# A change to a kernel

A Trainium2 kernel in raw Bass. Each change is traced through the code before it is run; then its result is given, and at the end why.

## The inputs

From the reference program:

~~~python
kernel_name = 'mk_macaron_d1_jaxref_r8_6d3c77'
~~~

The reference program's inputs, by name, type and shape:

~~~text
L0_attn_x: float32 [16, 256, 128]
L0_attn_ln_w: float32 [128]
L0_attn_ln_b: float32 [128]
L0_attn_w_q: float32 [128, 128]
L0_attn_w_kv: float32 [128, 256]
L0_attn_w_o: float32 [128, 128]
L0_attn_theta: float32 []
L0_ffn_router_w: float32 [64, 128]
L0_ffn_correction_bias: float32 [64]
L0_ffn_up_w: float32 [64, 128, 64]
L0_ffn_down_w: float32 [64, 64, 128]
L0_ffn_shared_up_w: float32 [128, 256]
L0_ffn_shared_down_w: float32 [256, 128]
~~~

## The kernel

This version passes the check below. Parts that the changes do not touch are left out, as marked.

~~~python
from contextlib import ExitStack
import concourse.bass as bass
import numpy as np
from concourse import mybir
F32 = mybir.dt.float32
F32R = mybir.dt.float32r
I32 = mybir.dt.int32
ALU = mybir.AluOpType
ACT = mybir.ActivationFunctionType
AX_X = mybir.AxisListType.X
P = 128
D = 128
TOKENS = 4096
TILE = 512
SUB = TILE // P
TILES = TOKENS // TILE
E = 64
I_MOE = 64
G = 8
GE = E // G
TOPK_GROUP = 4
SCALE = 2.5
I_SHARED = 256
RC = E * I_MOE // P
# ... lines 25 to 30 stand in the diff
BATCHES = TOKENS // T
BS = T // P
HEADS = 16
HD = 8
ND = 5
NF = ND + 1
VW = D + HEADS
EXT = 12
NEG = -3.0e38
# ... lines 40 to 43 left out
def bc(ap, axis, shape):
    return ap.unsqueeze(axis).to_broadcast(shape)
# ... lines 46 to 48 left out
    def done(self, instruction):
        self.n += 1
        instruction.then_inc(self.sem, 1)
        self.eng.wait_ge(self.sem, self.n)
# ... lines 53 to 56 left out
class Step:
    def __init__(self, h, u):
        self.h, self.u, self.n = h, u, 2 * h + u
    def next(self):
        return Step(self.h, 1) if self.u == 0 else Step(self.h + 1, 0)
    def prev(self):
        return Step(self.h, 0) if self.u == 1 else Step(self.h - 1, 1)
# ... lines 64 to 76 stand in the diff
    x2 = nc.dram_tensor("x_after_attn", (TOKENS, D), F32).ap()
    with ExitStack() as ctx:
        def sb(name, shape, dt=F32):
            return ctx.enter_context(nc.sbuf_tensor(name, shape, dt))
        def sem(name):
            return ctx.enter_context(nc.semaphore(name))
        banks = ctx.enter_context(nc.psum_tensor("banks", [P, 8, 512], F32))
        bank = [banks[:, i] for i in range(8)]
        up_hi = sb("up_hi", [P, NC, P], F32R)
        up_lo = sb("up_lo", [P, NC, P], F32R)
        down_hi = sb("down_hi", [P, NC, P], F32R)
        down_lo = sb("down_lo", [P, NC, P], F32R)
        up_raw = sb("up_raw", [P, NC, P])
        down_raw = sb("down_raw", [P, NC, P])
        sel = sb("sel", [P, E, I_MOE], F32R)
        rw = sb("rw", [P, E])
        biasB = sb("biasB", [P, E])
        ident = sb("ident", [P, P])
        ident2 = sb("ident2", [P, E])
        lower = sb("lower", [P, G, G])
# ... lines 97 to 105 left out
        xt = sb("xt", [P, 2, SUB, D])
        xo = sb("xo", [P, 2, SUB, D])
        stats = sb("stats", [P, SUB, 6])
        mv = sb("mv", [P, SUB, 2])
        small = sb("small", [P, 8, SUB])
        xn = sb("xn", [P, SUB, D])
        xTf = sb("xTf", [P, TILE])
        xT_hi = sb("xT_hi", [P, 2, TILE], F32R)
        xT_lo = sb("xT_lo", [P, 2, TILE], F32R)
        cT = sb("cT", [P, 2, TILE], F32R)
        scores = sb("scores", [P, SUB, E])
        sfc = sb("sfc", [P, SUB * G, GE])
        hi1 = sb("hi1", [P, SUB * G, 4])
        lo1 = sb("lo1", [P, SUB * G, 4])
        hi2 = sb("hi2", [P, SUB * G, 2])
# ... lines 121 to 133 stand in the diff
        cuts = [work[:, k * TILE:(k + 1) * TILE] for k in range(2 * NR + NG)]
        r, sq, g = cuts[0:NR], cuts[NR:2 * NR], cuts[2 * NR:]
        g_hi = sb("g_hi", [P, NG, TILE], F32R)
        g_lo = sb("g_lo", [P, NG, TILE], F32R)
        acc = xn[:].rearrange("p s d -> p (s d)")
        tabs = sb("tabs", [P, 4, T])
# ... lines 140 to 150 left out
        pair = ("u s d", dict(u=2, s=BS, d=D))
        xa, xr, xs, hn, hT, q_parts, qr, k_parts = room(down_raw[:].rearrange("p c d -> p (c d)"), [
            pair, pair, pair, pair, ("u t", dict(u=2, t=T)), ("w t", dict(w=2, t=T)), ("u t", dict(u=2, t=T)),
            ("s w d", dict(s=BS, w=2, d=D))])
        qf, at, atT = room(up_raw[:].rearrange("p c d -> p (c d)"), [("u f t", dict(u=2, f=NF, t=T)), pair, ("u t", dict(u=2, t=T))])
        a_stats = sb("a_stats", [P, BS, 6])
        a_mv = sb("a_mv", [P, BS, 2])
        a_small = sb("a_small", [P, 8, BS])
        kf, va, k_ext = room(work, [
            ("u s f d", dict(u=2, s=BS, f=NF, d=D)), ("u s w", dict(u=2, s=BS, w=VW)),
            ("s h e", dict(s=BS, h=HEADS, e=EXT))])
        rmat = trig[:].rearrange("p k a t -> p (k a t)")[:, 0:2 * (NF + 1) * VW]\
            .rearrange("p (u f w) -> p u f w", u=2, f=NF + 1)
        rz = sb("rz", [P, BS, HEADS])
        load_of = {n: sem(f"load_{n}") for n in
                   ["early", "table", "attn"] + [f"up{k}" for k in range(len(PIECES))] +
                   [f"down{k}" for k in range(len(PIECES))]}
        sel_ready = sem("sel_ready")
        up_hi_ready = sem("up_hi_ready")
        up_lo_ready = sem("up_lo_ready")
        down_hi_ready = sem("down_hi_ready")
        down_lo_ready = sem("down_lo_ready")
        ones_ready = sem("ones_ready")
# ... lines 174 to 180 stand in the diff
        A = {n: sem(f"at_{n}") for n in
             ["x_in0", "x_in1", "xr_in0", "xr_in1", "hn", "hTp", "hT", "qp", "kvp", "v", "q_read", "k_read",
              "qrot", "k_ext", "k_lin", "sq", "kf", "shift_a", "shift_b", "qf_a", "qf_b", "state", "sums_read", "rmat",
              "outp", "at", "atTp", "atT", "yp", "xo", "stored0", "stored1"]}
        trig_ready = sem("trig_ready")
        sin_ready = sem("sin_ready")
# ... lines 187 to 192 left out
        FIRST, LAST = Step(0, 0), Step(TILES // 2 - 1, 1)
        def load_x(sp, S, src, t):
            wait(sp, S["xo"], t.n - 1)
            sp.dma_start(xt[:, t.u], src_tile(src, t)).then_inc(S[f"x_in{t.u}"], 16)
        def src_tile(ap, t):
            return ap.rearrange("(n p) d -> p n d", p=P)[:, bass.ds(t.n * SUB, SUB), :]
        def store_x(sp, S, dst, t):
            sp.wait_ge(S["xo"], t.n + 1)
            sp.dma_start(src_tile(dst, t), xo[:, t.u]).then_inc(S[f"stored{t.u}"], 16)
        def sp_ffn_tile(sp, S, src, dst, t, first, last):
            if not first:
                store_x(sp, S, dst, t.prev())
            if not last:
                load_x(sp, S, src, t.next())
            elif S is S1:
# ... lines 208 to 291 stand in the diff
            nc.vector.tensor_tensor(xo[:, t.u].rearrange("p s d -> p (s d)"), XT,
# ... lines 293 to 298 stand in the diff
            wait(dve, S["g_lo"], n + 1 - NG)
            src, dst = sq[buf(t, c, NR)], g[buf(t, c, NG)]
            if c < RC:
                dve.wait_ge(S["cb"], t.n * RC + c + 1)
# ... lines 303 to 341 stand in the diff
            wait(act, S["xsplit"], t.n)
            nc.scalar.activation(xTf[:], XT, ACT.Copy).then_inc(S["xTf"], 1)
        def act_sigmoid(act, S, t):
            act.wait_ge(S["logits"], t.n + 1)
            wait(act, S["comb"], t.n)
            nc.scalar.activation(scores[:].rearrange("p s e -> p (s e)"), LG[:, 0:SUB * E],
                                 ACT.Sigmoid).then_inc(S["sig"], 1)
        def act_cT(act, S, t):
            act.wait_ge(S["ccT"], t.n + 1)
            wait(act, S["cb"], (t.n - 1) * RC)
            nc.scalar.activation(cT[:, t.u], CT, ACT.Copy).then_inc(S["cT"], 1)
        def act_acc(act, S, t):
            act.wait_ge(S["down"], (t.n + 1) * NC)
            nc.scalar.activation(acc, ACC[t.u], ACT.Copy).then_inc(S["acc"], 1)
        def act_relu(act, S, t, c):
            n = t.n * NC + c
            act.wait_ge(S["up"], n + 1)
            wait(act, S["sq"], n + 1 - NR)
            nc.scalar.activation(r[buf(t, c, NR)], H[c % 2], ACT.Relu).then_inc(S["relu"], 1)
        def act_square(act, S, t, c):
            n = t.n * NC + c
            act.wait_ge(S["relu"], n + 1)
# ... lines 364 to 369 stand in the diff
            nc.scalar.activation(g_hi[:, buf(t, c, NG)], g[buf(t, c, NG)], ACT.Copy).then_inc(S["g_hi"], 1)
# ... lines 371 to 404 stand in the diff
                    .then_inc(S["g_lo"], 1)
                if first and S is S1 and c in (0, 2, 4):
                    pool_low(pool, down_raw, down_hi, down_lo, down_hi_ready, down_lo_ready, 1 + c // 2)
        def pe_transpose_x(pe, S, t):
            pe.wait_ge(S["xn"], t.n + 1)
            wait(pe, S["xo"], t.n - 1)
            for s in range(SUB):
                i = nc.tensor.transpose(XT[:, s * P:(s + 1) * P], xn[:, s], ident[:])
            i.then_inc(S["xTp"], 1)
        def pe_router(pe, S, t):
            pe.wait_ge(S["xTf"], t.n + 1)
            wait(pe, S["cT"], t.n)
            for s in range(SUB):
                i = nc.tensor.matmul(LG[:, s * E:(s + 1) * E], xTf[:, s * P:(s + 1) * P], rw[:],
                                     start=True, stop=True)
            i.then_inc(S["logits"], 1)
        def pe_transpose_c(pe, S, t):
            pe.wait_ge(S["comb"], t.n + 1)
            wait(pe, S["sig"], t.n + 1)
            for s in range(SUB):
                i = nc.tensor.transpose(CT[:, s * P:(s + 1) * P],
                                        cc[:, s].rearrange("p a e -> p (a e)").bitcast(F32), ident[:])
            i.then_inc(S["ccT"], 1)
        def pe_transpose_out(pe, S, t):
            pe.wait_ge(S["acc"], t.n + 2)
            wait(pe, S["xTf"], t.n + 1)
            for s in range(SUB):
                i = nc.tensor.transpose(XT[:, s * P:(s + 1) * P], acc[:, s * P:(s + 1) * P], ident[:])
            i.then_inc(S["outT"], 1)
        def pe_down(pe, S, t, c):
            n = t.n * NC + c
            pe.wait_ge(S["g_lo"], n + 1)
            if c == 0:
                wait(pe, S["acc"], t.n)
            if isinstance(t.n, int) and t.n == 0 and S is S1 and c in starts:
                pe.wait_ge(down_lo_ready, 1 + starts.index(c))
            b = buf(t, c, NG)
            nc.tensor.matmul(ACC[t.u], down_hi[:, c], g_hi[:, b], start=(c == 0), stop=False)
            nc.tensor.matmul(ACC[t.u], down_hi[:, c], g_lo[:, b], start=False, stop=False)
            nc.tensor.matmul(ACC[t.u], down_lo[:, c], g_hi[:, b], start=False, stop=(c == NC - 1))\
                .then_inc(S["down"], 1)
        starts = [a for a, _ in PIECES]
        def pe_ffn_tile(pe, S, t, first, last):
            for c in range(NC):
                n = t.n * NC + c
                if c == 0:
                    pe.wait_ge(S["xsplit"], t.n + 1)
                wait(pe, S["relu"], n - 1)
                if first and S is S1 and c in starts:
                    pe.wait_ge(up_lo_ready, 1 + starts.index(c))
                nc.tensor.matmul(H[c % 2], up_hi[:, c], xT_hi[:, t.u], start=True, stop=False)
# ... lines 456 to 480 stand in the diff
            with eng.Fori(0, (TILES - 2) // 2) as it:
                step(Step(it, 1), False, False)
                step(Step(it + 1, 0), False, False)
            step(LAST, False, True)
        def sp_ffn(sp, S, src, dst):
            ffn_tiles(sp, lambda t, first, last: sp_ffn_tile(sp, S, src, dst, t, first, last))
            store_x(sp, S, dst, LAST)
        def act_ffn(act, S):
            act.sem_inc(S["acc"], 1)
            ffn_tiles(act, lambda t, first, last: act_ffn_tile(act, S, t, first, last))
        def dve_ffn(dve, S, own):
            ffn_tiles(dve, lambda t, first, last: dve_ffn_tile(dve, S, t, first, last, own))
        def pool_ffn(pool, S):
            ffn_tiles(pool, lambda t, first, last: pool_ffn_tile(pool, S, t, first))
        def pe_ffn_end(pe, S):
            for c in range(NC - LAG, NC):
                pe_down(pe, S, LAST, c)
# ... lines 498 to 501 left out
        Y = AT.rearrange("p (s d) -> p s d", s=BS)
        ST = banks[:, 4:6, 0:NF // 2 * (D + 1)].rearrange("p b (f w) -> p b f w", w=D + 1)
        QS = banks[:, 6].rearrange("p (w t) -> p w t", w=2)
        OUT = banks[:, 7, 0:BS * VW].rearrange("p (s w) -> p s w", s=BS)
        SUMS = banks[:, 7, BS * VW:(BS + 1) * VW]
        def tokens_of(ap, t):
            return ap.rearrange("(n p) d -> p n d", p=P)[:, bass.ds(t.n * BS, BS), :]
        def sp_load_a(sp, t):
            wait(sp, A["hn"], t.n - 1)
            sp.dma_start(xa[:, t.u], tokens_of(x1, t)).then_inc(A[f"x_in{t.u}"], 16)
        def sp_load_r(sp, t):
            wait(sp, A["xo"], t.n - 1)
            sp.dma_start(xr[:, t.u], tokens_of(x1, t)).then_inc(A[f"xr_in{t.u}"], 16)
# ... lines 515 to 538 stand in the diff
            ve.tensor_tensor(q_parts[:], Q, tab_q, ALU.mult).then_inc(A["q_read"], 1)
            dve.wait_ge(A["q_read"], t.n + 1)
            wait(dve, A["qf_b"], t.n - 1)
            wait(dve, A["sq"], t.n - 1)
            wait(dve, A["shift_b"], t.n - 1)
            ve.tensor_tensor(qr[:, t.u], q_parts[:, 0], q_parts[:, 1], ALU.add).then_inc(A["qrot"], 1)
            dve.wait_ge(A["kvp"], t.n + 1)
            ve.tensor_tensor(k_parts[:].rearrange("p s w d -> p s (w d)"), KV[:, :, 0:2 * D],
                             tabs[:, 0:2], ALU.mult).then_inc(A["k_read"], 1)
# ... lines 548 to 551 left out
            own.done(ve.tensor_tensor(k_ext[:, :, :, 0:HD], heads[:, :, 0], heads[:, :, 1], ALU.add))
# ... lines 553 to 555 left out
        def pool_a_key_features(pool, t):
            pool.wait_ge(A["k_ext"], t.n + 1)
            wait(pool, A["state"], t.n - 1)
            for d in range(1, ND):
                i = nc.gpsimd.tensor_tensor(kf[:, t.u, :, d].rearrange("p s (h e) -> p s h e", e=HD),
                                            k_ext[:, :, :, 0:HD], k_ext[:, :, :, d:d + HD], ALU.mult)
            i.then_inc(A["kf"], 1)
        def dve_a_query_features(dve, t, k):
# ... lines 564 to 566 left out
            nc.vector.tensor_tensor(qf[:, t.u, 1 + 2 * k:3 + 2 * k], QS, bc(qr[:, t.u], 1, [P, 2, T]), ALU.mult)\
                .then_inc(A["qf_a" if k == 0 else "qf_b"], 1)
        def dve_a_state(dve, t):
# ... lines 570 to 574 left out
            ve.tensor_tensor(half(rmat[:, t.u, 0:NF, 0:D]), ST[:, :, :, 0:D], half(mask[:, :, 0:D]), ALU.mult)
            ve.tensor_tensor(half(rmat[:, t.u, 0:NF, D:VW]), ST[:, :, :, D:D + 1].to_broadcast([P, 2, NF // 2, HEADS]),
                             half(mask[:, :, D:VW]), ALU.mult).then_inc(A["rmat"], 1)
        def dve_a_normalise(dve, t, own):
            ve = nc.vector
            dve.wait_ge(A["outp"], t.n + 1)
            own.done(ve.reciprocal(rz[:], OUT[:, :, D:VW]))
            wait(dve, A["atTp"], t.n - 1)
            heads = lambda ap: ap.rearrange("p s (h e) -> p s h e", e=HD)
            ve.tensor_tensor(heads(at[:, t.u]), heads(OUT[:, :, 0:D]), bc(rz[:], 3, [P, BS, HEADS, HD]), ALU.mult)\
                .then_inc(A["at"], 1)
        def dve_a_residual(dve, t):
# ... lines 587 to 589 left out
            nc.vector.tensor_tensor(xs[:, t.u], Y, xr[:, t.u], ALU.add).then_inc(A["xo"], 1)
        def act_a_linear_q(act, t):
# ... lines 592 to 594 left out
            nc.scalar.activation(qf[:, t.u, ND], qr[:, t.u], ACT.Copy).then_inc(A["sq"], 1)
# ... lines 596 to 602 left out
        def act_a_hT(act, t):
            act.wait_ge(A["hTp"], t.n + 1)
            wait(act, A["kvp"], t.n - 1)
            nc.scalar.activation(hT[:, t.u], T0, ACT.Identity, bias=lnb[:], scale=lnw[:]).then_inc(A["hT"], 1)
        def act_a_atT(act, t, t0):
            act.wait_ge(A["atTp"], t.n + 1)
            if t0:
                act.wait_ge(A["hTp"], t0.n + 1)
            wait(act, A["yp"], t.n - 1)
            nc.scalar.activation(atT[:, t.u], AT, ACT.Copy).then_inc(A["atT"], 1)
        def pe_a_hT(pe, t):
            pe.wait_ge(A["hn"], t.n + 1)
# ... lines 615 to 617 left out
            i.then_inc(A["hTp"], 1)
# ... lines 619 to 638 left out
        def pe_a_state(pe, t):
# ... lines 640 to 644 left out
            for f in range(NF):
                for s in range(BS):
                    nc.tensor.matmul(ST[:, f // (NF // 2), f % (NF // 2)], kf[:, t.u, s, f], va[:, t.u, s, 0:D + 1],
                                     start=(s == 0), stop=(s == BS - 1))
            for s in range(BS):
                i = nc.tensor.matmul(SUMS, ones[:], va[:, t.u, s], start=(s == 0), stop=(s == BS - 1))
            i.then_inc(A["state"], 1)
        def pe_a_out(pe, t):
            pe.wait_ge(A["qf_b"], t.n + 1)
            pe.wait_ge(A["sq"], t.n + 1)
# ... lines 655 to 657 left out
            for s in range(BS):
# ... lines 659 to 663 left out
        def pe_a_atT(pe, t):
            pe.wait_ge(A["at"], t.n + 1)
            wait(pe, A["atT"], t.n)
            wait(pe, A["xo"], t.n)
            wait(pe, A["hT"], min(BATCHES, t.n + STAGES - 1) if isinstance(t.n, int) else t.n + STAGES - 1)
            for s in range(BS):
                i = nc.tensor.transpose(AT[:, s * P:(s + 1) * P], at[:, t.u, s], ident[:])
            i.then_inc(A["atTp"], 1)
        def pe_a_y(pe, t):
            pe.wait_ge(A["atT"], t.n + 1)
            wait(pe, A["hT"], min(BATCHES, t.n + STAGES) if isinstance(t.n, int) else t.n + STAGES)
            for s in range(BS):
# ... lines 676 to 678 left out
        def stages(k, t):
            out = []
            for back in range(STAGES):
                busy = k is None or 0 <= k - back < BATCHES
                out.append(t if busy else None)
                t = t.prev()
            return out
        def sequences(eng, step):
            head = 6
            for k in range(head):
                step(stages(k, Step(k // 2, k % 2)), k)
            with eng.Fori(head // 2, BATCHES // 2) as it:
                step(stages(None, Step(it, 0)), None)
                step(stages(None, Step(it, 1)), None)
            for k in range(BATCHES, BATCHES + STAGES - 1):
                step(stages(k, Step(k // 2, k % 2)), k)
        def pe_a_step(pe, t, k):
            if k == 17:
                pe_transpose_x(pe, S2, FIRST)
# ... lines 698 to 703 left out
            if k == 18:
                pe_router(pe, S2, FIRST)
            if t[4]:
                pe_a_atT(pe, t[4])
            if t[0] and k != 0:
                pe_a_hT(pe, t[0])
            if t[3]:
                pe_a_out(pe, t[3])
            if t[4]:
# ... lines 713 to 719 stand in the diff
                dve_a_query_features(dve, t[2], 0)
                dve_a_state(dve, t[2])
                dve_a_query_features(dve, t[2], 1)
            if t[3]:
                dve_a_normalise(dve, t[3], own)
# ... lines 725 to 735 stand in the diff
                act_xTf(act, S2, FIRST)
            if t[2]:
                act_a_linear_q(act, t[2])
            if t[1]:
                act_a_keys(act, t[1])
            if t[0] and k != 0:
                act_a_hT(act, t[0])
            if k == 18:
                act_sigmoid(act, S2, FIRST)
            if t[4]:
                act_a_atT(act, t[4], t[0])
        def sp_a_step(sp, t, k):
            if k == 2:
                for u in range(2):
                    sp.wait_ge(S1[f"stored{u}"], 16 * (TILES // 2 + 1))
# ... lines 751 to 756 left out
            if k == 16:
                for u in range(2):
                    sp.wait_ge(A[f"stored{u}"], 16 * 2)
                load_x(sp, S2, x2, FIRST)
        def dve_trig_part(dve, c, own):
# ... lines 762 to 764 left out
            if c == 0:
                dve.wait_ge(load_of["table"], 16 * 4)
                own.done(ve.tensor_scalar(q, th[:, 0:1], 1.0 / 220.0, None, ALU.mult))
                own.done(ve.tensor_copy(th_hi[:], q))
                own.done(ve.tensor_tensor(th[:, 3:4], q, th_hi[:].bitcast(F32), ALU.subtract))
                own.done(ve.scalar_tensor_tensor(out=rest1, in0=th_hi[:].bitcast(F32), scalar=-220.0,
                                                 in1=th[:, 0:1], op0=ALU.mult, op1=ALU.add))
                own.done(ve.scalar_tensor_tensor(out=rest1, in0=th[:, 3:4], scalar=-220.0, in1=rest1,
                                                 op0=ALU.mult, op1=ALU.add))
                own.done(ve.scalar_tensor_tensor(out=q, in0=rest1, scalar=1.0 / 220.0, in1=q,
                                                 op0=ALU.mult, op1=ALU.add))
            if c == 1:
                own.done(ve.tensor_scalar(base, base, q, None, ALU.mult))
                own.done(ve.tensor_tensor(pos, pos, base, ALU.mult))
            if c == 2:
                own.done(ve.tensor_scalar(turns, pos, 1.0 / TWO_PI, ROUND, ALU.mult, ALU.add))
                own.done(ve.tensor_scalar(turns, turns, ROUND, None, ALU.subtract))
            if 3 <= c <= 5:
                own.done(ve.scalar_tensor_tensor(out=pos, in0=turns, scalar=-TWO_PI_PARTS[c - 3], in1=pos,
                                                 op0=ALU.mult, op1=ALU.add))
            if c == 6:
                ve.tensor_scalar(pos, pos, PI_BELOW, -PI_BELOW, ALU.min, ALU.max).then_inc(trig_ready, 1)
            if c == 9:
                dve.wait_ge(sin_ready, 1)
                own.done(ve.tensor_tensor(turns, turns, turns, ALU.mult))
                half, sg, sn = trig[:, 3], trig[:, 2], trig[:, 1]
                k_view = lambda ap: ap[:, 0].rearrange("p (s d) -> p s d", s=BS)
                ve.tensor_scalar(tab_k[:, :, 0], k_view(half), -2.0, 1.0, ALU.mult, ALU.add)
                ve.tensor_scalar(tab_q[:, 0], half[:, 1], -2.0, 1.0, ALU.mult, ALU.add)
                ve.tensor_tensor(tab_k[:, :, 1], k_view(sn), k_view(sg), ALU.mult)
                own.done(ve.tensor_tensor(tab_q[:, 1], sn[:, 1], sg[:, 1], ALU.mult))
# ... lines 796 to 799 left out
        def pool_low(pool, raw, hi, lo, hi_ready, ready, k):
            a, b = PIECES[k]
            pool.wait_ge(hi_ready, k + 1)
            nc.gpsimd.tensor_tensor(lo[:, a:b], raw[:, a:b], hi[:, a:b].bitcast(F32), ALU.subtract).then_inc(ready, 1)
        def act_setup_part(act, c):
            if c in (0, 2, 4):
                act_high_part(act, down_raw, down_hi, "down", down_hi_ready, 1 + c // 2)
# ... lines 807 to 811 left out
        def load_piece(eng, what, k, raw, routed, shared):
            a, b = PIECES[k]
            eng.dma_start(raw[:, a:min(b, RC)], routed[:, a:min(b, RC)]).then_inc(load_of[f"{what}{k}"], 16)
            if b == NC:
                eng.dma_start(raw[:, RC:NC], shared).then_inc(load_of[f"{what}{k}"], 16)
        @block.sync
        def _(sp):
            for S in (S1, A, S2):
                for u in range(2):
                    sp.sem_inc(S[f"stored{u}"], 16)
            load_x(sp, S1, x, FIRST)
            for k in range(len(PIECES)):
                load_piece(sp, "up", k, up_raw, up_w, s_up)
            for k in range(len(PIECES)):
                load_piece(sp, "down", k, down_raw, down_w, s_down)
            sp_ffn(sp, S1, x, x1)
# ... lines 828 to 830 left out
            sp_ffn(sp, S2, x2, out)
            for u in range(2):
                sp.wait_ge(S2[f"stored{u}"], 16 * (TILES // 2 + 1))
        @block.scalar
        def _(act):
            for dst, src in [(ident[:], ident_in), (rw[:], router_wT), (biasB[:], bias.partition_broadcast(P)),
                             (lower[:], lower_in), (ident2[:], ident2_in)]:
# ... lines 838 to 845 left out
            act_high_part(act, up_raw, up_hi, "up", up_hi_ready, 0)
            act_xTf(act, S1, FIRST)
            act_sigmoid(act, S1, FIRST)
            for k in (1, 2, 3):
                act_high_part(act, up_raw, up_hi, "up", up_hi_ready, k)
            act.wait_ge(load_of["early"], 16 * 5)
            nc.scalar.activation(sel[:], bc(ident2[:], 2, [P, E, I_MOE]), ACT.Copy).then_inc(sel_ready, 1)
            act_high_part(act, down_raw, down_hi, "down", down_hi_ready, 0)
            act_cT(act, S1, FIRST)
            act_ffn(act, S1)
            act.wait_ge(load_of["attn"], 16 * 10)
            act_a_hT(act, FIRST)
            act_acc(act, S1, LAST)
            sequences(act, lambda t, k: act_a_step(act, t, k))
            act_cT(act, S2, FIRST)
            act.wait_ge(A["yp"], BATCHES)
            act_ffn(act, S2)
            act_acc(act, S2, LAST)
        @block.gpsimd
        def _(pool):
# ... lines 866 to 868 left out
            pool_low(pool, down_raw, down_hi, down_lo, down_hi_ready, down_lo_ready, 0)
            pool_ffn(pool, S1)
            pool.wait_ge(S1["xo"], TILES)
            nc.gpsimd.memset(va[:, :, :, D:VW], 1.0).then_inc(ones_ready, 1)
            sequences(pool, lambda t, k: pool_a_key_features(pool, t[1]) if t[1] else None)
            pool_ffn(pool, S2)
# ... lines 875 to 884 stand in the diff
            dve.wait_ge(load_of["attn"], 16 * 10)
            sequences(dve, lambda t, k: dve_a_step(dve, t, k, own))
            dve.wait_ge(A["yp"], BATCHES)
            dve_ffn(dve, S2, own)
            dve_residual(dve, S2, LAST)
        @block.tensor
        def _(pe):
            pe.wait_ge(load_of["early"], 16 * 5)
            pe_transpose_x(pe, S1, FIRST)
            pe_router(pe, S1, FIRST)
            pe_transpose_c(pe, S1, FIRST)
            pe.wait_ge(sel_ready, 1)
            ffn_tiles(pe, lambda t, first, last: pe_ffn_tile(pe, S1, t, first, last))
            pe.wait_ge(load_of["attn"], 16 * 10)
            pe_a_hT(pe, FIRST)
            pe_ffn_end(pe, S1)
            pe.wait_ge(S1["xo"], TILES)
            pe.wait_ge(ones_ready, 2)
            sequences(pe, lambda t, k: pe_a_step(pe, t, k))
            pe_transpose_c(pe, S2, FIRST)
            pe.wait_ge(A["xo"], BATCHES)
            ffn_tiles(pe, lambda t, first, last: pe_ffn_tile(pe, S2, t, first, last))
            pe_ffn_end(pe, S2)
def constants():
    ident = np.eye(P, dtype=np.float32)
    ident2 = np.concatenate([np.eye(E, dtype=np.float32)] * 2, axis=0)
    lower = np.broadcast_to(np.tril(np.ones((G, G), np.float32), -1), (P, G, G)).copy()
# ... lines 912 to 929 left out
    return {"ident_in": ident, "ident2_in": ident2, "lower_in": lower, "shift_in": shift,
# ... lines 931 to 964 left out
~~~

## The check

Each version is built for the chip and then run in the instruction-level simulator with its race detector on. The run must end, and the outputs must be finite and agree with the reference within bounds. A version can fail by a data race, a semaphore race, a deadlock, NaN or inf, wrong values, a read of memory that it has not written, or a refusal by the build. The simulator fills memory that was never written with NaN and refuses most reads of bytes that still belong to an earlier tile. The race detector takes semaphore waits and drains, with what follows from them, as order. Queue order serves between TensorE's matmuls and transposes, except in the row-tile case below; on another engine it does not order a compute instruction's write after an earlier compute instruction's read, whatever the distance. It also counts as data races, when nothing orders them, two engines on one PSUM bank and 32-partition quadrant, reads included; two matmuls from different row tiles of one tiling mode into one bank and quadrant; and two Pool instructions in which different Q7 cores both read or both write the same 16 partitions, the cores being counted from each operand's start partition. A wait on an engine's compute instruction covers its earlier compute instructions. Most reads of SBUF or PSUM bytes last written under another tensor's name are refused, padding included.

## Change 1, to the kernel above

~~~diff
--- before.py
+++ after.py
@@ -25,6 +25,8 @@
 SC = I_SHARED // P
 NC = RC + SC
 LAG = 4
+BY_VECTOR = (1, 3, 5, 8, 18, 32)
+BY_SCALAR = tuple(c for c in range(NC) if c not in BY_VECTOR)
 PIECES = [(0, 8), (8, 16), (16, 24), (24, NC)]
 EPS = 1e-5
 T = 256
@@ -64,13 +66,12 @@
 def wait(eng, sem, value):
     if not isinstance(value, int) or value > 0:
         eng.wait_ge(sem, value)
-def rsqrt(v, own, y, tmp, a, rounds=4):
+def rsqrt_estimate(v, own, y, a):
     own.done(v.tensor_scalar(y.bitcast(I32), a.bitcast(I32), -0.5, float(0x5F3759DF), ALU.mult, ALU.add))
-    for _ in range(rounds):
-        own.done(v.tensor_tensor(tmp, y, y, ALU.mult))
-        own.done(v.tensor_tensor(tmp, tmp, a, ALU.mult))
-        own.done(v.tensor_scalar(tmp, tmp, -0.5, 1.5, ALU.mult, ALU.add))
-        own.done(v.tensor_tensor(y, y, tmp, ALU.mult))
+def rsqrt_newton(v, own, y, tmp, a):
+    own.done(v.tensor_tensor(tmp, y, y, ALU.mult))
+    own.done(v.scalar_tensor_tensor(out=tmp, in0=tmp, scalar=-0.5, in1=a, op0=ALU.mult, op1=ALU.mult))
+    own.done(v.scalar_tensor_tensor(out=y, in0=tmp, scalar=1.5, in1=y, op0=ALU.add, op1=ALU.mult))
 def build(nc, x, ln_w, ln_b, w_q, w_qs, w_k, w_ks, w_v, w_o, theta, router_wT, bias, up_w, down_w,
           s_up, s_down, ident_in, ident2_in, lower_in, shift_in, mask_in, pos_in, base_in, sign_in, out):
     x1 = nc.dram_tensor("x_after_ffn1", (TOKENS, D), F32).ap()
@@ -121,13 +122,11 @@
         lo2 = sb("lo2", [P, SUB * G, 2])
         mn = sb("mn", [P, SUB * G, 2])
         gsc = sb("gsc", [P, SUB, G])
-        cmpa = sb("cmpa", [P, SUB, G, G])
         cmpb = sb("cmpb", [P, SUB, G, G])
         gmask = sb("gmask", [P, SUB * G])
-        masked = sfc
         top8 = sb("top8", [P, SUB, 8])
         rest = sb("rest", [P, SUB, E])
-        comb = sb("comb", [P, SUB, E])
+        cmpa, comb = rest[:].rearrange("p s (g e) -> p s g e", e=G), rest
         cc = sb("cc", [P, SUB, 2, E], F32R)
         NR, NG = 2, 4
         work = sb("work", [P, (2 * NR + NG) * TILE])
@@ -174,7 +173,7 @@
         dve_own = sem("dve_own")
         def ffn_sems(tag):
             names = ["x_in0", "x_in1", "xn", "xTp", "xTf", "xsplit", "logits", "sig", "comb", "ccT", "cT", "up", "cb",
-                     "relu", "sq", "g", "g_hi", "g_lo", "down", "acc", "outT", "xo", "stored0", "stored1"]
+                     "relu", "sq", "g", "g_hi", "g_hiv", "g_lo", "down", "acc", "outT", "xo", "stored0", "stored1"]
             return {n: sem(f"{tag}_{n}") for n in names}
         S1 = ffn_sems("f1")
         S2 = ffn_sems("f2")
@@ -208,84 +207,95 @@
                 sp.wait_ge(S1["stored0"], 16 * 2)
                 sp_load_a(sp, Step(0, 0))
                 sp_load_a(sp, Step(0, 1))
-        def dve_norm(dve, S, t, own):
+        def dve_norm(dve, S, t, own, part):
             ve = nc.vector
-            dve.wait_ge(S[f"x_in{t.u}"], 16 * (t.h + 1))
-            for s in range(SUB):
-                i = ve.bn_stats(out=stats[:, s], in_=xt[:, t.u, s])
-            own.done(i)
-            for s in range(SUB):
-                i = ve.bn_aggr(out=mv[:, s], in_=stats[:, s])
-            own.done(i)
-            own.done(ve.tensor_scalar(small[:, 0], mv[:, :, 1], EPS, None, ALU.add))
-            rsqrt(ve, own, small[:, 1], small[:, 2], small[:, 0])
-            wait(dve, S["xTp"], t.n)
-            for s in range(SUB):
-                i = ve.tensor_scalar(xn[:, s], xt[:, t.u, s], mv[:, s, 0:1], small[:, 1, s:s + 1],
-                                     ALU.subtract, ALU.mult)
-            i.then_inc(S["xn"], 1)
-        def dve_split_x(dve, S, t, own):
+            rstd, tmp, var = small[:, 1], small[:, 2], small[:, 0]
+            if part == 0:
+                dve.wait_ge(S[f"x_in{t.u}"], 16 * (t.h + 1))
+                for s in range(SUB):
+                    i = ve.bn_stats(out=stats[:, s], in_=xt[:, t.u, s])
+                own.done(i)
+            if part == 1:
+                for s in range(SUB):
+                    i = ve.bn_aggr(out=mv[:, s], in_=stats[:, s])
+                own.done(i)
+                own.done(ve.tensor_scalar(var, mv[:, :, 1], EPS, None, ALU.add))
+                rsqrt_estimate(ve, own, rstd, var)
+            if part == 2:
+                rsqrt_newton(ve, own, rstd, tmp, var)
+                rsqrt_newton(ve, own, rstd, tmp, var)
+            if part == 3:
+                rsqrt_newton(ve, own, rstd, tmp, var)
+            if part == 4:
+                wait(dve, S["xTp"], t.n)
+                for s in range(SUB):
+                    i = ve.tensor_scalar(xn[:, s], xt[:, t.u, s], mv[:, s, 0:1], small[:, 1, s:s + 1],
+                                         ALU.subtract, ALU.mult)
+                i.then_inc(S["xn"], 1)
+        def dve_split_x(dve, S, t, own, part):
             ve = nc.vector
-            dve.wait_ge(S["xTf"], t.n + 1)
-            wait(dve, S["up"], (t.n - 1) * NC)
-            own.done(ve.tensor_copy(xT_hi[:, t.u], xTf[:]))
-            ve.tensor_tensor(xT_lo[:, t.u], xTf[:], xT_hi[:, t.u].bitcast(F32), ALU.subtract).then_inc(S["xsplit"], 1)
-        def dve_route_a(dve, S, t, own):
+            if part == 0:
+                dve.wait_ge(S["xTf"], t.n + 1)
+                wait(dve, S["up"], (t.n - 1) * NC)
+                own.done(ve.tensor_copy(xT_hi[:, t.u], xTf[:]))
+            if part == 1:
+                ve.tensor_tensor(xT_lo[:, t.u], xTf[:], xT_hi[:, t.u].bitcast(F32), ALU.subtract)\
+                    .then_inc(S["xsplit"], 1)
+        def dve_route(dve, S, t, own, part):
             ve = nc.vector
-            dve.wait_ge(S["sig"], t.n + 1)
-            f = sfc[:].rearrange("p (s g) e -> p s (g e)", s=SUB)
-            own.done(ve.tensor_tensor(f, scores[:], bc(biasB[:], 1, [P, SUB, E]), ALU.add))
-            ve.tensor_tensor(hi1[:], sfc[:, :, 0:4], sfc[:, :, 4:8], ALU.max)
-            own.done(ve.tensor_tensor(lo1[:], sfc[:, :, 0:4], sfc[:, :, 4:8], ALU.min))
-            ve.tensor_tensor(hi2[:], hi1[:, :, 0:2], hi1[:, :, 2:4], ALU.max)
-            ve.tensor_tensor(mn[:], hi1[:, :, 0:2], hi1[:, :, 2:4], ALU.min)
-            own.done(ve.tensor_tensor(lo2[:], lo1[:, :, 0:2], lo1[:, :, 2:4], ALU.max))
-            own.done(ve.tensor_tensor(lo2[:], lo2[:], mn[:], ALU.max))
-        def dve_route_b(dve, S, t, own):
-            ve = nc.vector
-            ve.tensor_tensor(hi1[:, :, 0:1], hi2[:, :, 0:1], hi2[:, :, 1:2], ALU.max)
-            ve.tensor_tensor(mn[:, :, 0:1], hi2[:, :, 0:1], hi2[:, :, 1:2], ALU.min)
-            own.done(ve.tensor_tensor(lo1[:, :, 0:1], lo2[:, :, 0:1], lo2[:, :, 1:2], ALU.max))
-            own.done(ve.tensor_tensor(lo1[:, :, 0:1], lo1[:, :, 0:1], mn[:, :, 0:1], ALU.max))
-            gs = gsc[:].rearrange("p s g -> p (s g)").unsqueeze(2)
-            own.done(ve.tensor_tensor(gs, hi1[:, :, 0:1], lo1[:, :, 0:1], ALU.add))
-        def dve_route_c(dve, S, t, own):
-            ve = nc.vector
+            m = sfc[:].rearrange("p (s g) e -> p s (g e)", s=SUB)
+            if part == 0:
+                dve.wait_ge(S["sig"], t.n + 1)
+                own.done(ve.tensor_tensor(m, scores[:], bc(biasB[:], 1, [P, SUB, E]), ALU.add))
+            if part == 1:
+                ve.tensor_tensor(hi1[:], sfc[:, :, 0:4], sfc[:, :, 4:8], ALU.max)
+                own.done(ve.tensor_tensor(lo1[:], sfc[:, :, 0:4], sfc[:, :, 4:8], ALU.min))
+                ve.tensor_tensor(hi2[:], hi1[:, :, 0:2], hi1[:, :, 2:4], ALU.max)
+                ve.tensor_tensor(mn[:], hi1[:, :, 0:2], hi1[:, :, 2:4], ALU.min)
+                own.done(ve.tensor_tensor(lo2[:], lo1[:, :, 0:2], lo1[:, :, 2:4], ALU.max))
+            if part == 2:
+                own.done(ve.tensor_tensor(lo2[:], lo2[:], mn[:], ALU.max))
+                ve.tensor_tensor(hi1[:, :, 0:1], hi2[:, :, 0:1], hi2[:, :, 1:2], ALU.max)
+                ve.tensor_tensor(mn[:, :, 0:1], hi2[:, :, 0:1], hi2[:, :, 1:2], ALU.min)
+                own.done(ve.tensor_tensor(lo1[:, :, 0:1], lo2[:, :, 0:1], lo2[:, :, 1:2], ALU.max))
+                own.done(ve.tensor_tensor(lo1[:, :, 0:1], lo1[:, :, 0:1], mn[:, :, 0:1], ALU.max))
+                gs = gsc[:].rearrange("p s g -> p (s g)").unsqueeze(2)
+                own.done(ve.tensor_tensor(gs, hi1[:, :, 0:1], lo1[:, :, 0:1], ALU.add))
             other = bc(gsc[:], 2, [P, SUB, G, G])
             mine = bc(gsc[:], 3, [P, SUB, G, G])
-            own.done(ve.tensor_tensor(cmpb[:], other, mine, ALU.is_equal))
-            ve.tensor_tensor(cmpa[:], other, mine, ALU.is_gt)
-            own.done(ve.tensor_tensor(cmpb[:], cmpb[:], bc(lower[:], 1, [P, SUB, G, G]), ALU.mult))
-        def dve_route_d(dve, S, t, own):
-            ve = nc.vector
-            own.done(ve.tensor_tensor(cmpa[:], cmpa[:], cmpb[:], ALU.add))
-            own.done(ve.tensor_reduce(out=gmask[:].rearrange("p (s g) -> p s g", s=SUB), in_=cmpa[:],
-                                      axis=AX_X, op=ALU.add))
-            own.done(ve.tensor_scalar(gmask[:], gmask[:], TOPK_GROUP - 0.5, None, ALU.is_lt))
-            own.done(ve.tensor_tensor(masked[:], sfc[:], bc(gmask[:], 2, [P, SUB * G, GE]), ALU.mult))
-        def dve_route_e(dve, S, t, own):
-            ve = nc.vector
-            m = masked[:].rearrange("p (s g) e -> p s (g e)", s=SUB)
-            for s in range(SUB):
-                i = ve.max(top8[:, s], m[:, s])
-            own.done(i)
-            for s in range(SUB):
-                i = ve.match_replace(out=rest[:, s], in_to_replace=top8[:, s], in_values=m[:, s], imm_value=NEG)
-            own.done(i)
-        def dve_route_f(dve, S, t, own):
-            ve = nc.vector
-            own.done(ve.scalar_tensor_tensor(out=comb[:], in0=rest[:], scalar=NEG / 2, in1=scores[:],
-                                             op0=ALU.is_lt, op1=ALU.mult))
-            own.done(ve.tensor_reduce(out=small[:, 3], in_=comb[:], axis=AX_X, op=ALU.add))
-            own.done(ve.tensor_scalar(small[:, 3], small[:, 3], 1e-20, None, ALU.add))
-            own.done(ve.reciprocal(small[:, 4], small[:, 3]))
-            own.done(ve.tensor_scalar(small[:, 4], small[:, 4], 0.5 * SCALE, None, ALU.mult))
-        def dve_route_g(dve, S, t, own):
-            ve = nc.vector
-            own.done(ve.tensor_tensor(comb[:], comb[:], bc(small[:, 4], 2, [P, SUB, E]), ALU.mult))
-            wait(dve, S["ccT"], t.n)
-            own.done(ve.tensor_copy(cc[:, :, 0], comb[:]))
-            ve.tensor_tensor(cc[:, :, 1], comb[:], cc[:, :, 0].bitcast(F32), ALU.subtract).then_inc(S["comb"], 1)
+            if part == 3:
+                own.done(ve.tensor_tensor(cmpb[:], other, mine, ALU.is_equal))
+                ve.tensor_tensor(cmpa, other, mine, ALU.is_gt)
+            if part == 4:
+                own.done(ve.tensor_tensor(cmpb[:], cmpb[:], bc(lower[:], 1, [P, SUB, G, G]), ALU.mult))
+                own.done(ve.tensor_tensor(cmpa, cmpa, cmpb[:], ALU.add))
+            if part == 5:
+                own.done(ve.tensor_reduce(out=gmask[:].rearrange("p (s g) -> p s g", s=SUB), in_=cmpa,
+                                          axis=AX_X, op=ALU.add))
+                own.done(ve.tensor_scalar(gmask[:], gmask[:], TOPK_GROUP - 0.5, None, ALU.is_lt))
+                own.done(ve.tensor_tensor(sfc[:], sfc[:], bc(gmask[:], 2, [P, SUB * G, GE]), ALU.mult))
+            if part == 6:
+                for s in range(SUB):
+                    i = ve.max(top8[:, s], m[:, s])
+                own.done(i)
+            if part in (7, 8):
+                for s in range(SUB // 2 * (part - 7), SUB // 2 * (part - 6)):
+                    i = ve.match_replace(out=rest[:, s], in_to_replace=top8[:, s], in_values=m[:, s], imm_value=NEG)
+                own.done(i)
+            if part == 9:
+                own.done(ve.scalar_tensor_tensor(out=comb[:], in0=rest[:], scalar=NEG / 2, in1=scores[:],
+                                                 op0=ALU.is_lt, op1=ALU.mult))
+                own.done(ve.tensor_reduce(out=small[:, 3], in_=comb[:], axis=AX_X, op=ALU.add))
+            if part == 10:
+                own.done(ve.tensor_scalar(small[:, 3], small[:, 3], 1e-20, None, ALU.add))
+                own.done(ve.reciprocal(small[:, 4], small[:, 3]))
+                own.done(ve.tensor_scalar(small[:, 4], small[:, 4], 0.5 * SCALE, None, ALU.mult))
+                own.done(ve.tensor_tensor(comb[:], comb[:], bc(small[:, 4], 2, [P, SUB, E]), ALU.mult))
+            if part == 11:
+                wait(dve, S["ccT"], t.n)
+                own.done(ve.tensor_copy(cc[:, :, 0], comb[:]))
+                ve.tensor_tensor(cc[:, :, 1], comb[:], cc[:, :, 0].bitcast(F32), ALU.subtract)\
+                    .then_inc(S["comb"], 1)
         def dve_residual(dve, S, t):
             dve.wait_ge(S["outT"], t.n + 1)
             dve.wait_ge(S[f"stored{t.u}"], 16 * (t.h + 1))
@@ -293,6 +303,9 @@
                                     xt[:, t.u].rearrange("p s d -> p (s d)"), ALU.add).then_inc(S["xo"], 1)
         def buf(t, c, count):
             return (t.u * NC + c) % count
+        def high_made(t, c):
+            name, chunks = ("g_hiv", BY_VECTOR) if c in BY_VECTOR else ("g_hi", BY_SCALAR)
+            return name, t.n * len(chunks) + chunks.index(c) + 1
         def dve_weigh(dve, S, t, c):
             n = t.n * NC + c
             dve.wait_ge(S["sq"], n + 1)
@@ -303,39 +316,39 @@
                 nc.vector.tensor_tensor(dst, src, CB[c % 2], ALU.mult).then_inc(S["g"], 1)
             else:
                 nc.vector.tensor_scalar(dst, src, 0.5, None, ALU.mult).then_inc(S["g"], 1)
+        def dve_high(dve, S, t, c):
+            n = t.n * NC + c
+            dve.wait_ge(S["g"], n + 1)
+            wait(dve, S["down"], n + 1 - NG)
+            nc.vector.tensor_copy(g_hi[:, buf(t, c, NG)], g[buf(t, c, NG)]).then_inc(S["g_hiv"], 1)
+        NORM_AT = (10, 11, 12, 13, 14)
+        SPLIT_AT = (16, 17)
+        ROUTE_AT = tuple(range(19, 31))
         def dve_ffn_tile(dve, S, t, first, last, own):
             for c in range(NC):
                 dve_weigh(dve, S, t, c)
+                if c in BY_VECTOR:
+                    dve_high(dve, S, t, c)
                 if first and S is S1:
                     dve_trig_part(dve, c, own)
-                if last and S is S1 and c in (12, 16):
-                    dve_a_norm(dve, Step(0, (c - 12) // 4), own)
-                if c == LAG + 5 and not first:
+                if last and S is S1 and 11 <= c < 16:
+                    dve_a_norm(dve, Step(0, 0), own, c - 11)
+                if last and S is S1 and 17 <= c < 22:
+                    dve_a_norm(dve, Step(0, 1), own, c - 17)
+                if c == LAG + 3 and not first:
                     dve_residual(dve, S, t.prev())
                 if last:
                     continue
-                if c == 10:
-                    dve_norm(dve, S, t.next(), own)
-                if c == 15:
-                    dve_split_x(dve, S, t.next(), own)
-                if c == 18:
-                    dve_route_a(dve, S, t.next(), own)
-                if c == 19:
-                    dve_route_b(dve, S, t.next(), own)
-                if c == 20:
-                    dve_route_c(dve, S, t.next(), own)
-                if c == 22:
-                    dve_route_d(dve, S, t.next(), own)
-                if c == 24:
-                    dve_route_e(dve, S, t.next(), own)
-                if c == 26:
-                    dve_route_f(dve, S, t.next(), own)
-                if c == 27:
-                    dve_route_g(dve, S, t.next(), own)
+                if c in NORM_AT:
+                    dve_norm(dve, S, t.next(), own, NORM_AT.index(c))
+                if c in SPLIT_AT:
+                    dve_split_x(dve, S, t.next(), own, SPLIT_AT.index(c))
+                if c in ROUTE_AT:
+                    dve_route(dve, S, t.next(), own, ROUTE_AT.index(c))
             own.clear()
-        def dve_route(dve, S, t, own):
-            for f in (dve_route_a, dve_route_b, dve_route_c, dve_route_d, dve_route_e, dve_route_f, dve_route_g):
-                f(dve, S, t, own)
+        def dve_whole(part_of, parts, dve, S, t, own):
+            for part in range(parts):
+                part_of(dve, S, t, own, part)
         def act_xTf(act, S, t):
             act.wait_ge(S["xTp"], t.n + 1)
             wait(act, S["logits"], t.n)
@@ -364,6 +377,8 @@
             wait(act, S["g"], n + 1 - NR)
             nc.scalar.activation(sq[buf(t, c, NR)], r[buf(t, c, NR)], ACT.Square).then_inc(S["sq"], 1)
         def act_high(act, S, t, c):
+            if c in BY_VECTOR:
+                return
             n = t.n * NC + c
             act.wait_ge(S["g"], n + 1)
             wait(act, S["down"], n + 1 - NG)
@@ -371,34 +386,31 @@
         def act_ffn_tile(act, S, t, first, last):
             for c in range(NC):
                 act_relu(act, S, t, c)
-                if c >= 1:
-                    act_square(act, S, t, c - 1)
-                elif not first:
-                    act_square(act, S, t.prev(), NC - 1)
                 if c >= 2:
                     act_high(act, S, t, c - 2)
                 elif not first:
                     act_high(act, S, t.prev(), NC - 2 + c)
+                act_square(act, S, t, c)
                 if first and S is S1:
                     act_setup_part(act, c)
                 if c == LAG and not first:
                     act_acc(act, S, t.prev())
                 if last:
                     continue
-                if c == 14:
+                if c == 17:
                     act_xTf(act, S, t.next())
-                if c == 17:
+                if c == 19:
                     act_sigmoid(act, S, t.next())
-                if c == 31:
+                if c == 33:
                     act_cT(act, S, t.next())
             if last:
-                act_square(act, S, t, NC - 1)
                 act_high(act, S, t, NC - 2)
                 act_high(act, S, t, NC - 1)
         def pool_ffn_tile(pool, S, t, first):
             for c in range(NC):
                 n = t.n * NC + c
-                pool.wait_ge(S["g_hi"], n + 1)
+                made, count = high_made(t, c)
+                pool.wait_ge(S[made], count)
                 wait(pool, S["down"], n + 1 - NG)
                 b = buf(t, c, NG)
                 nc.gpsimd.tensor_tensor(g_lo[:, b], g[b], g_hi[:, b].bitcast(F32), ALU.subtract)\
@@ -456,25 +468,25 @@
                 nc.tensor.matmul(H[c % 2], up_hi[:, c], xT_lo[:, t.u], start=False, stop=False)
                 nc.tensor.matmul(H[c % 2], up_lo[:, c], xT_hi[:, t.u], start=False, stop=True)\
                     .then_inc(S["up"], 1)
+                if c >= LAG:
+                    pe_down(pe, S, t, c - LAG)
+                elif not first:
+                    pe_down(pe, S, t.prev(), NC - LAG + c)
                 if c < RC:
                     if c == 0:
                         pe.wait_ge(S["cT"], t.n + 1)
                     wait(pe, S["g"], n - 1)
                     nc.tensor.matmul(CB[c % 2], sel[:, 2 * c:2 * c + 2].rearrange("p a b -> p (a b)"), cT[:, t.u],
                                      start=True, stop=True).then_inc(S["cb"], 1)
-                if c >= LAG:
-                    pe_down(pe, S, t, c - LAG)
-                elif not first:
-                    pe_down(pe, S, t.prev(), NC - LAG + c)
-                if c == LAG + 3 and not first:
+                if c == LAG + 2 and not first:
                     pe_transpose_out(pe, S, t.prev())
                 if last:
                     continue
-                if c == 13:
+                if c == 16:
                     pe_transpose_x(pe, S, t.next())
-                if c == 16:
+                if c == 18:
                     pe_router(pe, S, t.next())
-                if c == 30:
+                if c == 33:
                     pe_transpose_c(pe, S, t.next())
         def ffn_tiles(eng, step):
             step(FIRST, True, False)
@@ -515,24 +527,32 @@
         def sp_store(sp, t):
             sp.wait_ge(A["xo"], t.n + 1)
             sp.dma_start(tokens_of(x2, t), xs[:, t.u]).then_inc(A[f"stored{t.u}"], 16)
-        def dve_a_norm(dve, t, own):
+        def dve_a_norm(dve, t, own, part):
             ve = nc.vector
-            dve.wait_ge(A[f"x_in{t.u}"], 16 * (t.h + 1))
-            for s in range(BS):
-                i = ve.bn_stats(out=a_stats[:, s], in_=xa[:, t.u, s])
-            own.done(i)
-            for s in range(BS):
-                i = ve.bn_aggr(out=a_mv[:, s], in_=a_stats[:, s])
-            own.done(i)
-            var, r1, tmp = a_mv[:, :, 1], a_small[:, 1], a_small[:, 3]
-            own.done(ve.tensor_scalar(tmp, var, EPS, EPS, ALU.add, ALU.mult))
-            own.done(ve.tensor_tensor(a_small[:, 0], tmp, var, ALU.add))
-            rsqrt(ve, own, r1, tmp, a_small[:, 0])
-            wait(dve, A["hTp"], t.n - 1)
-            for s in range(BS):
-                i = ve.tensor_scalar(hn[:, t.u, s], xa[:, t.u, s], a_mv[:, s, 0:1], a_small[:, 1, s:s + 1],
-                                     ALU.subtract, ALU.mult)
-            i.then_inc(A["hn"], 1)
+            var, both, rstd, tmp = a_mv[:, :, 1], a_small[:, 0], a_small[:, 1], a_small[:, 3]
+            if part == 0:
+                dve.wait_ge(A[f"x_in{t.u}"], 16 * (t.h + 1))
+                for s in range(BS):
+                    i = ve.bn_stats(out=a_stats[:, s], in_=xa[:, t.u, s])
+                own.done(i)
+                for s in range(BS):
+                    i = ve.bn_aggr(out=a_mv[:, s], in_=a_stats[:, s])
+                own.done(i)
+            if part == 1:
+                own.done(ve.tensor_scalar(tmp, var, EPS, EPS, ALU.add, ALU.mult))
+                own.done(ve.tensor_tensor(both, tmp, var, ALU.add))
+                rsqrt_estimate(ve, own, rstd, both)
+            if part == 2:
+                rsqrt_newton(ve, own, rstd, tmp, both)
+                rsqrt_newton(ve, own, rstd, tmp, both)
+            if part == 3:
+                rsqrt_newton(ve, own, rstd, tmp, both)
+            if part == 4:
+                wait(dve, A["hTp"], t.n - 1)
+                for s in range(BS):
+                    i = ve.tensor_scalar(hn[:, t.u, s], xa[:, t.u, s], a_mv[:, s, 0:1], a_small[:, 1, s:s + 1],
+                                         ALU.subtract, ALU.mult)
+                i.then_inc(A["hn"], 1)
         def dve_a_rotate(dve, t, own):
             ve = nc.vector
             dve.wait_ge(A["qp"], t.n + 1)
@@ -713,7 +733,8 @@
                 pe_a_y(pe, t[4])
         def dve_a_step(dve, t, k, own):
             if t[0] and k not in (0, 1):
-                dve_a_norm(dve, t[0], own)
+                for part in range(5):
+                    dve_a_norm(dve, t[0], own, part)
             if t[1]:
                 dve_a_rotate(dve, t[1], own)
             if t[2]:
@@ -725,11 +746,11 @@
             if t[4]:
                 dve_a_residual(dve, t[4])
             if k == 16:
-                dve_norm(dve, S2, FIRST, own)
+                dve_whole(dve_norm, len(NORM_AT), dve, S2, FIRST, own)
             if k == 17:
-                dve_split_x(dve, S2, FIRST, own)
+                dve_whole(dve_split_x, len(SPLIT_AT), dve, S2, FIRST, own)
             if k == 18:
-                dve_route(dve, S2, FIRST, own)
+                dve_whole(dve_route, len(ROUTE_AT), dve, S2, FIRST, own)
             own.clear()
         def act_a_step(act, t, k):
             if k == 17:
@@ -875,10 +896,10 @@
         @block.vector
         def _(dve):
             own = Own(dve, dve_own)
-            dve_norm(dve, S1, FIRST, own)
-            dve_split_x(dve, S1, FIRST, own)
+            dve_whole(dve_norm, len(NORM_AT), dve, S1, FIRST, own)
+            dve_whole(dve_split_x, len(SPLIT_AT), dve, S1, FIRST, own)
             dve.wait_ge(load_of["early"], 16 * 5)
-            dve_route(dve, S1, FIRST, own)
+            dve_whole(dve_route, len(ROUTE_AT), dve, S1, FIRST, own)
             own.clear()
             dve_ffn(dve, S1, own)
             dve_residual(dve, S1, LAST)
~~~

### Trace

1. Hunks in order.
 - Constants `BY_VECTOR` (6 chunks) and `BY_SCALAR` (the other 28 of NC = 34).
 - `rsqrt` becomes an estimate plus a fused Newton step, three rounds instead of four.
 - `cmpa` and `comb` become views of `rest`.
 - One more semaphore per FFN, `g_hiv`.
 - Norm, split and route on Vector are cut into 5, 2 and 12 parts. `high_made` and `dve_high` are added. Residual moves to c=7.
 - Scalar order becomes relu(c), high(c-2), square(c), with xTf at 17, sigmoid at 19, cT at 33.
 - Pool waits on `g_hi` or `g_hiv`.
 - PE runs down(c-4) before CB(c). The out transpose moves to 6, the x transpose to 16, the router to 18, the c transpose to 33.
 - The attention norm is cut into parts, and callers of the FFN norm, split and route outside `dve_ffn_tile` use `dve_whole`.

2. Newton arithmetic. `tmp = y*y`, then `(tmp * -0.5) * a`, then `(tmp + 1.5) * y` equals y(1.5 - 0.5·a·y²). The estimate is off by about 3.4e-2. The rounds give about 1.8e-3, 5e-6, then fp32 rounding, so dropping the fourth costs nothing visible. Each op goes through `own.done`, so both the read-after-write and the in-place writes are fenced.

3. Counts in `high_made`. Scalar makes chunks in rising order and returns early for the six. For tile 0, chunk 0 needs `g_hi` 1, chunk 2 needs 2, chunk 33 needs 28. Tile 1, chunk 0 needs 29. On Vector, chunk 1 needs `g_hiv` 1, chunk 32 needs 6, and tile 1 chunk 1 needs 7. At the tile edge `act_high(act, S, t.prev(), NC - 2 + c)` gives 32 (skipped) and 33. The last tile does the same after its loop. One engine increments each semaphore, so no wait can be met by a different increment.

4. Does `dve_high` overwrite a `g_hi` slot still in use? Slot is (34u + c) % 4, and 68 % 4 = 0, so chunk n reuses the slot of n-4. `wait(dve, S["down"], n + 1 - NG)` covers the PE reads of n-4. That down waited on `g_lo`, so Pool's read of the slot ended too. Its source `g` is fenced by `dve.wait_ge(S["g"], n + 1)`, which the automatic DRAIN after every DVE op would not give: the Trainium skill's Vector page says that this DRAIN does not make a same-engine read-after-write safe. Rewriting `g` in `dve_weigh` waits on `g_lo` of n-4, after that chunk's high. The F32R copy out of fp32 has the same form as that for `xT_hi`.

5. Can that wait deadlock? At c=5 Vector needs down(1). PE iteration 5 issues up(5), down(1), CB(5); `dve_weigh` 5 itself needs CB(5), so down(1) is already ahead. At c=32 there is no CB wait, yet down(28) is in PE iteration 32, needing only up(32), which needs relu(30), and g_lo(28), made long before. Next tile c=1 needs down(31), in PE iteration 1 before CB(1); its g_hi(31) came from Scalar iteration 33. At c=3, down(33) needs g_hi(33), which is Scalar's next-tile iteration 1. No cycle appears.

6. Scalar's new order. Square(c) waits g(c-2); Vector makes that from sq(c-2) and CB(c-2), both earlier. High(c-2) waits g(c-2) and down(c-6). Relu(c) waits sq(c-2), already issued. PE down(c-4) needs g_hi(c-4), from Scalar iteration c-2, whose relu needs only up(c-2). First trips: c=0 relu, square; c=1 relu, square; c=2 relu, high(0), square. `sq[buf]` is overwritten only after the `g` that read it.

7. Vector at c=16 blocks on `xTf`, which Scalar issues only at its iteration 17. Is that a ring? Scalar 17 needs up(17), g(15) for high(15) and square(17), and xTp. Vector has already done weigh(16). Up(17) needs relu(15) and follows PE iteration 16, where CB(16) needs g(14) and the transpose needs `xn` from Vector c=14. All are behind the block, so it opens.

8. Routing at c=19 waits `sig`. Scalar 19 needs up(19), g(17) and logits; PE issues the router at the end of 18 after CB(18), needing g(16), and xTf from Scalar 17. Vector has passed 18, including its high(18), whose down(14) precedes CB(18). Part 11 falls at c=30, the c transpose at PE 33, and cT at Scalar 33, which blocks only until that transpose. PE's next CB(0) waits for cT.

9. The alias on `rest`. Part 3 writes `cmpa` without `own.done`; part 4's cmpb multiply is fenced and comes later, covering it before the add reads it. Part 5's reduction ends through `own.done` before parts 7 and 8 write `rest` (s = 0,1 then 2,3). Part 9 is an exact in-place pass. Part 11's last subtract reads `comb` and increments only `comb`. Could the next tile's `cmpa` write race with that read? Norm's own waits, on later Vector instructions, lie between. The view is of the same tensor, with 64 = 8·8, and every byte is written before its read.

10. Other route scratch. In part 2, `hi1`, `mn` and `lo1` are rewritten only after the first fenced `lo2` op, behind the part 1 reads. In the norm, `mv` and `small[:, 1]` are read last by the unfenced `xn` writes; the next part 0 fences before part 1 rewrites `mv`. Small rows 0–2 and 3–4 stay apart.

11. `xn` doubles as `acc`. Scalar writes it at c=4, PE transposes at 6, Vector's residual at 7 waits `outT`, and norm part 4 writes at 14. XT: the transpose at 6 follows up(c=0), which waited `xsplit` and therefore that tile's xTf; the x transpose at 16 waits the residual's `xo`. So the bank never has two engines.
 SP loads next x after `xo` from c=7; the norm waits at c=10.

12. Last tile of FFN 1. Residual at 7 lets SP store and then load the attention inputs, awaited at 11 and 17. Step 0's part 4 reads `a_mv` unfenced, but step 1's part 0 fences before `a_mv` is rewritten. PE's `pe_a_hT(FIRST)` needs hn from c=15, before `pe_ffn_end`; g_hi(33) comes after Scalar's loop without needing it.

13. First tile, `dve_trig_part` at c=9 waits `sin_ready`; the Scalar line that makes it is left out. Squares now come one iteration earlier, and with Vector past weigh(9) Scalar can still reach iteration 11, as the old high(c-2) allowed, so the bound is no tighter. `Own.clear` is also left out, and its place is unchanged.

14. Resources. Two tiles of 1 KiB per partition go away; two semaphores come, roughly a hundred against the 256 on the core, of which some are reserved. `dve_whole` is called with parts 5, 2 and 12, matching the functions.

15. Weighing: no fault stands. The riskiest new access is Vector's write of `g_hi` into a slot that PE and Pool read, closed by `wait(dve, S["down"], n + 1 - NG)` with down placed ahead of CB. The version is expected to pass.

Verdict before the run: it passes the check (chance of passing: 88 in 100).

### Result

The version passed the check.

## Why change 1 passed

A near version deadlocked:

~~~text
DeadlockException: Deadlock detected!
simulate(): machine quiescent with 11 timeline(s) still parked — deadlock:
  Core 0: DVE waits for SP, SP waits for DVE.
  The program has branches, so an instruction said to be still to come may never run.
  Core 0: DVE is stuck at I-5195 (BNStats, kernel.py:216): f1_x_in0 (Sem118) is 16 and must be >= 32. SP I-100 (DMACopy, kernel.py:195) would add 16, but comes 4 instructions after I-11861, where SP is stuck.
[cut]
~~~

From that version to this one (the hunks that bear on the fault; 4 others are left out):

~~~diff
--- before.py
+++ after.py
@@ -323,7 +322,7 @@
             wait(dve, S["down"], n + 1 - NG)
             nc.vector.tensor_copy(g_hi[:, buf(t, c, NG)], g[buf(t, c, NG)]).then_inc(S["g_hiv"], 1)
-        NORM_AT = (6, 7, 8, 10, 11)
-        SPLIT_AT = (15, 17)
-        ROUTE_AT = tuple(range(17, 30))
+        NORM_AT = (10, 11, 12, 13, 14)
+        SPLIT_AT = (16, 17)
+        ROUTE_AT = tuple(range(19, 31))
         def dve_ffn_tile(dve, S, t, first, last, own):
             for c in range(NC):
@@ -337,5 +336,5 @@
                 if last and S is S1 and 17 <= c < 22:
                     dve_a_norm(dve, Step(0, 1), own, c - 17)
-                if c == LAG + 5 and not first:
+                if c == LAG + 3 and not first:
                     dve_residual(dve, S, t.prev())
                 if last:
~~~

The place that could most easily have broken is the order of residual and norm on Vector's queue. In tile n, `sp_ffn_tile` runs `store_x(sp, S, dst, t.prev())`, which waits for `S["xo"]` of tile n-1, and only then `load_x` for tile n+1. `dve_residual(dve, S, t.prev())` makes that `xo`; norm part 0 for tile n+1 waits on that load. So the residual must stand ahead of the norm.

This version has `if c == LAG + 3 and not first:` (c=7) and `NORM_AT = (10, 11, 12, 13, 14)`. The near version had the residual at `LAG + 5` (c=9) and `NORM_AT = (6, 7, 8, 10, 11)`. In tile 1 its norm at c=6 waited for `f1_x_in0` at 16·(1+1) = 32. Only tile 0's load had arrived, 16. SP's load is said to come after SP's own stuck instruction, likely the `xo` wait in `store_x`, whose increment lay at c=9 behind the stuck BNStats.

Tile 0 escapes, since its first SP step has no store and the load's own `wait(sp, S["xo"], t.n - 1)` is for 0 there. For this ring, moving the norm to 10 would suffice even with the residual at 9, the original kernel's order (norm at 10). Moving the residual to 7 alone would not. The rule is the Trainium skill's: its PSUM page says that VectorE's queue is strict FIFO, so instructions queued behind a blocked wait do not run.

The trace in hindsight. The forecast was right. Step 11 decided it: "SP loads next x after `xo` from c=7; the norm waits at c=10." It did not spell out that SP's store wait stands before the load. Step 15 names the `g_hi` slot as the riskiest access, while the near run broke on the residual order.

Step 6 is false in "whose relu needs only up(c-2)": `act_relu` also has `wait(act, S["sq"], n + 1 - NR)`, so it needs sq(c-4). That square is issued earlier on Scalar, and the conclusion stands.

Step 13 rested on the left-out line that makes `sin_ready` and on the unseen `Own.clear`. The pass settles those, and the rings of steps 5, 7 and 8, for the simulator. A chip run is not run.

To carry over. When work on an in-order queue is moved to other loop slots, follow each wait through the other engine's queue back to its increment, and check that the increment is not issued later on the waiting queue, starting with the first trip that is not special-cased.
